# A change to a kernel

A Trainium2 kernel in Tile. Each change is traced through the code before it is run; then its result is given, and at the end why.

## The inputs

From the reference program:

~~~python
kernel_name = 'mk_adj_resnorm_d4_adj_256_a861c8'
~~~

The reference program's inputs, by name, type and shape:

~~~text
x: float32 [128, 64, 256]
adj: float32 [128, 64, 64]
nodemask: float32 [128, 64]
L0_gnn_weight: float32 [5, 256, 256]
L0_gnn_w_ih: float32 [768, 256]
L0_gnn_w_hh: float32 [768, 256]
L0_gnn_b_ih: float32 [768]
L0_gnn_b_hh: float32 [768]
L1_gnn_epsilon: float32 []
L1_gnn_W1: float32 [256, 1024]
L1_gnn_b1: float32 [1024]
L1_gnn_rms_weight: float32 [1024]
L1_gnn_W2: float32 [1024, 256]
L1_gnn_b2: float32 [256]
L3_gnn_W_w: float32 [256, 256]
L3_gnn_W_b: float32 [256]
L3_gnn_a_w: float32 [512]
L3_gnn_a_b: float32 [1]
~~~

## The kernel

This version passes the check below. Lines that stand in the diff are not repeated here, as marked.

~~~python
from collections import deque
from contextlib import ExitStack
import numpy as np
import concourse.bass as bass
import concourse.tile as tile
from concourse import mybir
from concourse.masks import make_identity
from concourse._compat import with_exitstack
F32 = mybir.dt.float32
I32 = mybir.dt.int32
AF = mybir.ActivationFunctionType
OP = mybir.AluOpType
P = 128
LN_EPS = 1e-5
RMS_EPS = 1e-6
MIN_NORM = 1e-15
MAX_ARG = float(np.float32(1 - 1e-7))
MAX_NORM = 1.0 - 0.004
SERIES_BELOW = 0.25
BANKS = 8
class Buf:
    def __init__(self, make, slot=None, bank=False):
        self.make, self.slot, self.bank = make, slot, bank
        self.ap, self.uses, self.left = None, [], 0
    def __getitem__(self, i):
        return self.tile()[i]
    def tile(self):
        if self.ap is None:
            self.ap = self.make()
        return self.ap
class Op:
    __slots__ = ("eng", "us", "run", "stream", "n", "need", "then", "at", "bufs", "opens")
    def __init__(self, eng, us, run, stream, n):
        self.eng, self.us, self.run, self.stream, self.n = eng, us, run, stream, n
# ... lines 35 to 41 stand in the diff
        self.ops = []
        self.streams.append(self.ops)
    def op(self, eng, us, run, w=(), r=()):
        o = Op(eng, us, run, len(self.streams) - 1, len(self.ops))
        before = set()
        for accesses, writes in ((r, False), (w, True)):
            for a in accesses:
                b, part = a if isinstance(a, tuple) else (a, None)
                if not b.uses and b.slot is not None:
                    ring = self.slots.setdefault(b.slot[0], deque(maxlen=b.slot[1]))
                    if len(ring) == b.slot[1]:
                        before.update(u[0] for u in ring[0].uses)
                    ring.append(b)
                for u, p, wr in b.uses:
                    if (wr or writes) and (p is None or part is None or p == part):
                        before.add(u)
        before.discard(o)
        touched = set()
        for accesses, writes in ((r, False), (w, True)):
            for a in accesses:
                b, part = a if isinstance(a, tuple) else (a, None)
                if b.bank and not b.uses:
                    o.opens = b
                b.uses.append((o, part, writes))
                if b not in touched:
                    touched.add(b)
                    b.left += 1
        o.bufs = [b for b in touched if b.bank]
        o.need = len(before)
# ... lines 71 to 76 stand in the diff
        banks = [0.0] * BANKS
        left = sum(len(ops) for ops in self.streams)
        first = 0
        while left:
            best = None
            for s in range(first, min(first + 5, len(queues))):
                for e, q in queues[s].items():
                    opened = False
                    for i, o in zip(range(self.AHEAD[e]), q):
                        if o.opens is not None and (opened or not banks):
                            opened = True
                            continue
                        if o.opens is not None and o.need:
                            opened = True
                        if o.need:
                            continue
                        t = max(clock[e], o.at, banks[0] if o.opens is not None else 0.0)
                        if best is None or (t, s, o.n) < best[0]:
                            best = (t, s, o.n), o
            (t, s, _), o = best
            queues[s][o.eng].remove(o)
            o.run()
            end = t + o.us
            clock[o.eng] = end
            if o.opens is not None:
# ... lines 102 to 112 stand in the diff
                first += 1
@with_exitstack
def kernel_body(
    ctx: ExitStack,
    tc: tile.TileContext,
    x: bass.AP,
    adj: bass.AP,
    nodemask: bass.AP,
    w_msg: bass.AP,
    w_ih: bass.AP,
    w_hh: bass.AP,
    b_ih: bass.AP,
    b_hh: bass.AP,
    epsilon: bass.AP,
    w1: bass.AP,
    b1: bass.AP,
    rms_w: bass.AP,
    w2: bass.AP,
    b2: bass.AP,
    att_w: bass.AP,
    att_b: bass.AP,
    a_w: bass.AP,
    a_b: bass.AP,
    out: bass.AP,
):
    nc = tc.nc
    B, N, D = x.shape
    L = w_msg.shape[0]
    H = w1.shape[1]
    assert 2 * N == P and D == 2 * P and H % P == 0 and B % 8 == 0
    NB = 4
    G = 2 * NB
    R = NB * P
    KD = D // P
# ... lines 147 to 153 stand in the diff
    small = ctx.enter_context(tc.tile_pool(name="small", bufs=2))
    psum = ctx.enter_context(tc.tile_pool(name="psum", bufs=BANKS, space=bass.MemoryType.PSUM))
    flow = Flow()
    quads = [slice(t * N, (t + 1) * N) for t in range(2)]
    def fixed(shape, name):
# ... lines 159 to 171 stand in the diff
        flow.op("DVE", 0.16 + 0.0011 * n, run, w, r)
    def act(n, run, w, r):
        flow.op("ACT", 0.16 + 0.001 * n, run, w, r)
    def pool(us, run, w, r=()):
        flow.op("POOL", us, run, w, r)
# ... lines 177 to 183 stand in the diff
    def tiles_of(t):
        return t.rearrange("p (b n) -> p b n", n=P)
    def over(t, n):
        return t.unsqueeze(1).to_broadcast([P, n, t.shape[-1]])
# ... lines 188 to 204 stand in the diff
    ones = const.tile([P, 1], F32, name="ones")
    nc.vector.memset(ones, 1.0)
    p_half = const.tile([P, NB], F32, name="p_half")
    nc.vector.memset(p_half, 0.5)
    m_half = const.tile([P, NB], F32, name="m_half")
    nc.vector.memset(m_half, -0.5)
    load(0)
    def gate_w(name):
        return fixed([P, KD, D], name)
    a12, na22, w_hn = gate_w("a12"), gate_w("na22"), gate_w("w_hn")
    a11, s1, s2, s3, s4, w_in = ([gate_w(f"{n}_{l}") for l in range(L)] for n in ("a11", "s1", "s2", "s3", "s4", "w_in"))
    wattT = gate_w("wattT")
    NV = 3 * KD
    NC = 2 * NV + 2 * KH
# ... lines 219 to 226 stand in the diff
            vecs[at:at + n, :], v.rearrange("(c p) -> c p", p=P)), [(vecs, at)])
        at += n
# ... lines 229 to 246 stand in the diff
    ps_c = bank("ps_cols")
    turn(lambda: nc.tensor.transpose(ps_c[:, :NC], vecs.tile(), ident[:NC, :NC]), [ps_c], [vecs, ident])
    dve(32, lambda: nc.vector.tensor_copy(cols.tile(), ps_c[:, :NC]), [cols], [ps_c])
    ps_n = bank("ps_nm")
    turn(lambda: nc.tensor.transpose(ps_n[:, :NBLK], nmr.tile(), ident[:NBLK, :NBLK]), [ps_n], [nmr, ident])
    dve(32, lambda: nc.vector.tensor_copy(nm.tile(), ps_n[:, :NBLK]), [nm], [ps_n])
    def halves():
        nc.vector.tensor_add(half_b[:, :2 * KD], cols[:, :2 * KD], cols[:, NV:NV + 2 * KD])
        nc.vector.tensor_copy(half_b[:, 2 * KD:], cols[:, NV + 2 * KD:2 * NV])
        nc.vector.tensor_scalar(half_b.tile(), half_b.tile(), 0.5, None, OP.mult)
    dve(300, halves, [half_b], [cols])
    def turned(src, nf, out_of):
        for i in range((nf + 3) // 4):
            n = min(4, nf - 4 * i)
            for k in range(KD):
                ps = bank("ps_w")
                raw = raw_of[src.tensor.name, i]
                for c in range(n):
                    turn(lambda ps=ps, raw=raw, c=c, k=k: nc.tensor.transpose(
                        ps[:, c * P:(c + 1) * P], raw[:, c, k * P:(k + 1) * P], ident.tile()), [ps], [raw, ident])
                out_of(i, k, ps)
    def hh_out(i, k, ps):
        if i == 0:
            dve(256, lambda: nc.vector.tensor_copy(a12[:, k, :], ps[:, :D]), [(a12, k)], [ps])
# ... lines 271 to 277 stand in the diff
    turned(w_hh, 3 * KD, hh_out)
    turned(w_ih, 3 * KD, ih_out)
    for l in range(L):
        ps = bank("ps_wmT")
        for e in range(KD):
            for k in range(KD):
# ... lines 284 to 293 stand in the diff
                for e in range(KD):
                    pe(n, lambda ps=ps, wmT=wmT, e=e, k=k, i=i, n=n: matmul(
                        ps[:, :n], wmT[:, e, k * P:(k + 1) * P], wihT[e][:, i * 512:i * 512 + n], e, KD),
                        [ps], [wmT, (wihT[e], i)])
                for dst, at in (((a11[l], 0), (a21, D)) if i == 0 else ((w_in[l], 0),)):
                    act(256, lambda ps=ps, k=k, dst=dst, at=at: nc.scalar.copy(dst[:, k, :], ps[:, at:at + D]),
                        [(dst, k)], [ps])
        def sums(e, us, l=l, a21=a21):
            v = nc.vector if e == "DVE" else nc.gpsimd
            for o, x0, x1 in ((s1[l], a21, na22), (s2[l], s1[l], a11[l]), (s3[l], a11[l], a21), (s4[l], a12, s2[l])):
                flow.op(e, us, lambda o=o, x0=x0, x1=x1: v.tensor_sub(o.tile(), x0.tile(), x1.tile()), [o], [x0, x1])
        sums("DVE", 0.7) if l == 0 else sums("POOL", 1.04)
    load(1)
    w1s = fixed([P, KD, H], "w1s")
    flow.op("ACT", 0.1, lambda: nc.scalar.dma_start(w1s.tile(), w1.rearrange("(k p) h -> p k h", p=P)), [w1s])
    w2s = fixed([P, KH, D], "w2s")
    flow.op("ACT", 0.1, lambda: nc.scalar.dma_start(w2s.tile(), w2.rearrange("(k p) d -> p k d", p=P)), [w2s])
    turned(att_w, KD, lambda i, k, ps: dve(256, lambda: nc.vector.tensor_copy(wattT[:, k, :], ps[:, :D]),
                                           [(wattT, k)], [ps]))
    def everywhere(v, n, name):
        t = fixed([P, n], name)
        flow.op("POOL", 0.8, lambda: nc.gpsimd.dma_start(
            t.tile(), bass.AP(tensor=v.tensor, offset=v.offset, ap=[[0, P], [1, n]])), [t])
        return t
    eps_c = everywhere(epsilon, 1, "eps_c")
    b2_r = everywhere(b2, D, "b2_r")
    wb_r = everywhere(att_b, D, "wb_r")
    a_r = everywhere(a_w, 2 * D, "a_r")
    ab_c = everywhere(a_b, 1, "ab_c")
    def bih(i):
        return cols[:, i:i + 1]
    def b1c(c):
        return cols[:, 2 * NV + c:2 * NV + c + 1]
    def rmsc(c):
        return cols[:, 2 * NV + KH + c:2 * NV + KH + c + 1]
    junk_d = fixed([P, D], "junk_d")
    junk_a = fixed([P, D], "junk_a")
    def group(g):
        s = g % NF
# ... lines 333 to 342 stand in the diff
            ps = bank("ps_T")
            for j in range(2):
                for c in range(KD):
                    turn(lambda j=j, c=c: nc.tensor.transpose(
                        ps[:, c * HR + j * P:c * HR + (j + 1) * P], src[:, 2 * n + j, c * P:(c + 1) * P], ident.tile()),
                        [ps], [(src, 2 * n + j)])
            act(512, lambda: nc.scalar.copy(dst[:, :, half(n)], blocks_of(ps.tile())), [(dst, n)], [ps])
        def rows_of(src, n):
            ps = bank("ps_hr")
            for j in range(2):
                for c in range(KD):
                    turn(lambda j=j, c=c: nc.tensor.transpose(
                        ps[:, j * D + c * P:j * D + (c + 1) * P],
                        src[:, c, (2 * n + j) * P:(2 * n + j + 1) * P], ident.tile()), [ps], [(src, n)])
            return ps
        def aggregate(dst, src, b0, n):
            ps = bank("ps_agg")
            for j in range(2):
                for c in range(KD):
                    pe(128, lambda j=j, c=c: matmul(
                        ps[:, c * HR + j * P:c * HR + (j + 1) * P], src[:, b0 + j, c * P:(c + 1) * P],
                        ed[:, 2 * n + j, :], 0, 1), [ps], [(src, b0 + j), ed])
            act(512, lambda: nc.scalar.copy(dst[:, :, half(n)], blocks_of(ps.tile())), [(dst, n)], [ps])
        def product(ps, w, v, first, last, r):
            for c in range(KD):
                for k in range(KD):
                    pe(256, lambda c=c, k=k: nc.tensor.matmul(
# ... lines 370 to 376 stand in the diff
                dve(256, lambda b=b: nc.vector.bn_stats(st[:, b, :], y[:, b, :]), [(st, b)], [(y, b)])
# ... lines 378 to 384 stand in the diff
                    [(o, b)], [(y, b), mv, rstd])
            return o
# ... lines 387 to 418 stand in the diff
                return t[0][:, t[1] * KD:(t[1] + 1) * KD, :]
            def minus(o, x0, x1, r):
                pool(1.04, lambda: nc.gpsimd.tensor_sub(view(o), x0(), x1()), [o], r)
            def of(t, n):
                return lambda: t[:, :, half(n)]
            def k_of(t, n):
                return lambda k: t[:, k, half(n)]
            def k_view(t):
                return lambda k: t[0][:, t[1] * KD + k, :]
            minus(t1, of(a, 1), of(a, 0), [a])
            minus(t2, of(h, 1), lambda: view(t1), [(h, 1), t1])
            minus(t3, of(h, 1), of(a, 1), [(h, 1), (a, 1)])
            minus(t4, lambda: view(t2), of(h, 0), [t2, (h, 0)])
            hnb = u("y", f"hnb{l}", (P, KD, R))
            for c in range(KD):
                ps = bank("p_hn")
                for k in range(KD):
                    pe(512, lambda ps=ps, c=c, k=k, h=h: matmul(
                        ps.tile(), w_hn[:, k, c * P:(c + 1) * P], h[:, k, :], k, KD), [ps], [w_hn, h])
# ... lines 438 to 447 stand in the diff
                for c in range(KD):
# ... lines 449 to 492 stand in the diff
            for j in range(2):
# ... lines 494 to 515 stand in the diff
            for k in range(KD):
                pe(512, lambda ps=ps, k=k, c=c: matmul(
                    ps.tile(), w1s[:, k, c * P:(c + 1) * P], agg[:, k, :], k, KD), [ps], [w1s, agg])
# ... lines 519 to 525 stand in the diff
                dve(512, lambda sq=sq: nc.vector.tensor_add(sqs.tile(), sqs.tile(), sq.tile()), [sqs], [sqs, sq])
        ps = bank("ps_ss")
        for b in range(NB):
            pe(1, lambda ps=ps, b=b: matmul(ps[:, b:b + 1], sqs[:, b * P:(b + 1) * P], ones, 0, 1), [ps], [sqs])
        ms, rms = tiny("ms"), tiny("rms")
        dve(4, lambda ps=ps: nc.vector.tensor_scalar(ms.tile(), ps[:, :NB], 1.0 / H, RMS_EPS, OP.mult, OP.add),
            [ms], [ps])
        pool(1.04, lambda: nc.gpsimd.tensor_tensor(rms.tile(), ms.tile(), m_half, OP.pow), [rms], [ms])
        ps_r = bank("ps_rms")
# ... lines 535 to 552 stand in the diff
                b = 2 * h + j
                for k in range(KH):
                    pe(256, lambda ps=ps, b=b, j=j, k=k: matmul(
                        ps[:, j * D:(j + 1) * D], hid[k][0][:, hid[k][1], b * P:(b + 1) * P], w2s[:, k, :], k, KH),
                        [ps], [hid[k], w2s])
# ... lines 558 to 569 stand in the diff
        dve(4, lambda: nc.vector.tensor_scalar(xn.tile(), xn.tile(), MIN_NORM, None, OP.max), [xn], [xn])
        dve(4, lambda: nc.vector.reciprocal(rn.tile(), xn.tile()), [rn], [xn])
        dve(4, lambda: nc.vector.tensor_scalar(xn.tile(), xn.tile(), MAX_ARG, None, OP.min), [xn], [xn])
        dve(4, lambda: nc.vector.tensor_scalar(fac.tile(), xn.tile(), -1.0, 1.0, OP.mult, OP.add), [fac], [xn])
        dve(4, lambda: nc.vector.reciprocal(fac.tile(), fac.tile()), [fac], [fac])
        dve(4, lambda: nc.vector.scalar_tensor_tensor(fac.tile(), xn.tile(), 1.0, fac.tile(), OP.add, OP.mult),
            [fac], [xn, fac])
        act(2600, lambda: nc.scalar.activation(fac.tile(), fac.tile(), AF.Ln), [fac], [fac])
        def series():
            nc.vector.tensor_mul(n2.tile(), xn.tile(), xn.tile())
            nc.vector.tensor_scalar(ser.tile(), n2.tile(), 1.0 / 13.0, None, OP.mult)
            for q in (11, 9, 7, 5, 3):
                nc.vector.scalar_tensor_tensor(ser.tile(), ser.tile(), 1.0 / q, n2.tile(), OP.add, OP.mult)
            nc.vector.tensor_scalar(ser.tile(), ser.tile(), 1.0, None, OP.add)
            nc.vector.tensor_scalar(near.tile(), xn.tile(), SERIES_BELOW, None, OP.is_lt)
        dve(1250, series, [n2, ser, near], [xn])
# ... lines 586 to 592 stand in the diff
        us = tiny("ss")
        sup = [bank("ps_sup") for _ in range(NB // 2)]
        for h in range(NB // 2):
            for j in range(2):
                b = 2 * h + j
                pe(256, lambda b=b, j=j, ps=sup[h]: matmul(
                    ps[:, j * D:(j + 1) * D], adjT[:, b, :], tan[:, b, :], 0, 1), [sup[h]], [adjT, (tan, b)])
            for j in range(2):
# ... lines 601 to 607 stand in the diff
        act(64, lambda: nc.scalar.activation(th.tile(), unb.tile(), AF.Tanh), [th], [unb])
        def onto_ball():
            nc.vector.tensor_mul(th.tile(), th.tile(), urn.tile())
            nc.vector.tensor_mul(un.tile(), th.tile(), un.tile())
            nc.vector.tensor_scalar(un.tile(), un.tile(), MIN_NORM, None, OP.max)
            nc.vector.reciprocal(un.tile(), un.tile())
            nc.vector.tensor_scalar(un.tile(), un.tile(), MAX_NORM, 1.0, OP.mult, OP.min)
            nc.vector.tensor_mul(th.tile(), th.tile(), un.tile())
        dve(4, lambda: nc.vector.reciprocal(urn.tile(), unb.tile()), [urn], [unb])
        dve(800, onto_ball, [th, un], [th, un, urn])
        y2 = rows("y", "y2")
        for b in range(NB):
# ... lines 620 to 629 stand in the diff
            pool(0.11, lambda h=h: nc.gpsimd.memset(ho[h][:, :, D:D + 1], 1.0), [(ho[h], 1)])
            for j in range(2):
                b = 2 * h + j
                for k in range(KD):
                    pe(256, lambda ps=ps, b=b, j=j, k=k: matmul(
                        ps[:, j * D:(j + 1) * D], agg[:, k, b * P:(b + 1) * P], wattT[:, k, :], k, KD),
                        [ps], [(agg, h), wattT])
            dve(512, lambda ps=ps, h=h: nc.vector.tensor_tensor(
                ho[h][:, :, :D], blocks_of(ps.tile()), over(wb_r.tile(), 2), OP.add), [(ho[h], 0)], [ps, wb_r])
            for j in range(2):
                b = 2 * h + j
# ... lines 641 to 652 stand in the diff
                lg[q], tiles_of(ps_e.tile())[q, :, q], ef[q, 1, :].unsqueeze(2).to_broadcast([N, NB, N]), OP.add),
                [(lg, t)], [ps_e, ef])
        act(256, lambda: nc.scalar.activation(lg.tile(), lg.tile(), AF.Exp, bias=ab_c.tile()), [lg], [lg, ab_c])
        for t in range(2):
            q = quads[t]
            dve(256, lambda q=q: nc.vector.tensor_mul(ed[q, :, q], lg[q], adjT[q, :, q]), [(ed, t)], [lg, adjT])
        y3 = rows("y", "y3")
        rd = tiny("rd")
        for b in range(NB):
            ps = bank("ps_att")
            pe(257, lambda ps=ps, b=b: matmul(ps[:, :D + 1], ed[:, b, :], ho[b // 2][:, b % 2, :], 0, 1),
               [ps], [ed, ho[b // 2]])
            dve(4, lambda ps=ps, b=b: nc.vector.reciprocal(rd[:, b:b + 1], ps[:, D:D + 1]), [(rd, b)], [ps])
# ... lines 666 to 672 stand in the diff
        group(g)
    flow.issue()
_INS = ['x', 'adj', 'nodemask', 'L0_gnn_weight', 'L0_gnn_w_ih', 'L0_gnn_w_hh', 'L0_gnn_b_ih', 'L0_gnn_b_hh',
        'L1_gnn_epsilon', 'L1_gnn_W1', 'L1_gnn_b1', 'L1_gnn_rms_weight', 'L1_gnn_W2', 'L1_gnn_b2',
        'L3_gnn_W_w', 'L3_gnn_W_b', 'L3_gnn_a_w', 'L3_gnn_a_b']
_OUTS = [((128, 64, 256), 'float32')]
def kernel(**inputs):
    import numpy as _np
    import concourse.bacc as _bacc
    import concourse.tile as _tile
    from concourse import mybir as _mybir
    from concourse.bass_utils import run_bass_kernel_spmd as _run
    nc = _bacc.Bacc("TRN2", target_bir_lowering=False, num_devices=1)
    arrays, args = {}, []
    for name in _INS:
        a = _np.ascontiguousarray(inputs[name])
        if a.ndim == 0:
            a = a.reshape(1)
        arrays[f"in_{name}_dram"] = a
        args.append(nc.dram_tensor(f"in_{name}_dram", a.shape, _mybir.dt.from_np(a.dtype), kind="ExternalInput").ap())
    for i, (shape, dtype) in enumerate(_OUTS):
        dt = _mybir.dt.from_np(_np.dtype(dtype))
        args.append(nc.dram_tensor(f"out_{i}_dram", shape, dt, kind="ExternalOutput").ap())
    with _tile.TileContext(nc) as tc:
        kernel_body(tc, *args)
    r = _run(nc, [arrays], core_ids=[0])
    got = tuple(r.results[0][f"out_{i}_dram"] for i in range(len(_OUTS)))
    return got[0]
~~~

## The check

Each version is built for the chip and then run in the instruction-level simulator with its race detector on. The run must end, and the outputs must be finite and agree with the reference within bounds. A version can fail by a data race, a semaphore race, a deadlock, NaN or inf, wrong values, a read of memory that it has not written, or a refusal by the build. The simulator fills memory that was never written with NaN and refuses most reads of bytes that still belong to an earlier tile. Tile gives a tile its slot at its first write; tiles of one tag take their slots in the order in which the code first writes them, while other ready work may be reordered; a deadlock over slots is found when the kernel is built.

## Change 1, to the kernel above

~~~diff
--- before.py
+++ after.py
@@ -35,7 +35,7 @@
         self.need, self.then, self.at, self.bufs, self.opens = 0, [], 0.0, (), None
 class Flow:
     AHEAD = {"PE": 32, "DVE": 10, "ACT": 10, "POOL": 4, "SP": 2}
-    HOP = 0.15
+    HOPS = {"from PE": 0.3, "to PE": 0.4, "else": 0.2}
     def __init__(self):
         self.streams, self.slots = [], {}
     def stream(self):
@@ -71,6 +71,10 @@
         for u in before:
             u.then.append(o)
         self.ops.append(o)
+    def hop(self, e, to):
+        if e == to:
+            return 0.0
+        return self.HOPS["from PE" if e == "PE" else "to PE" if to == "PE" else "else"]
     def issue(self):
         clock = dict.fromkeys(self.AHEAD, 0.0)
         queues = [{e: deque(o for o in ops if o.eng == e) for e in clock} for ops in self.streams]
@@ -102,11 +106,11 @@
                 banks.pop(0)
             for u in o.then:
                 u.need -= 1
-                u.at = max(u.at, end + (self.HOP if u.eng != o.eng else 0.0))
+                u.at = max(u.at, end + self.hop(o.eng, u.eng))
             for b in o.bufs:
                 b.left -= 1
                 if not b.left:
-                    banks.append(end + self.HOP)
+                    banks.append(end + self.hop(o.eng, "PE"))
                     banks.sort()
             left -= 1
             while first < len(queues) and not any(queues[first].values()):
@@ -147,7 +151,7 @@
     KH = H // P
     NG = B // G
     NBLK = B // 2
-    NF = 2
+    NF = 3
     HR = R // 2
     const = ctx.enter_context(tc.tile_pool(name="const", bufs=1))
     work = ctx.enter_context(tc.tile_pool(name="work", bufs=1))
@@ -159,13 +163,15 @@
         return Buf(lambda: const.tile(shape, F32, name=name))
     def bank(name):
         return Buf(lambda: psum.tile([P, 512], F32, tag="bank", name=name), bank=True)
+    def bufs(tag):
+        return 2 if tag == "h" else 1
     def unit(tag, s, name, shape=(P, R), bufs=1):
         t = f"{tag}{s}"
         return Buf(lambda: work.tile(list(shape), F32, tag=t, name=name, bufs=bufs), slot=(t, bufs))
     def matmul(o, lhsT, rhs, k, nk):
         nc.tensor.matmul(o, lhsT, rhs, start=(k == 0), stop=(k == nk - 1))
     def pe(n, run, w, r):
-        flow.op("PE", {512: 0.86, 256: 0.44, 257: 0.46, 128: 0.33}.get(n, 0.3), run, w, r)
+        flow.op("PE", {512: 0.86, 256: 0.435, 257: 0.44, 128: 0.23}.get(n, 0.3), run, w, r)
     def turn(run, w, r):
         flow.op("PE", 0.11, run, w, r)
     def dve(n, run, w, r):
@@ -177,7 +183,6 @@
     x_rows = x.rearrange("(g b t) n d -> g (t n) b d", b=NB, t=2)
     out_rows = out.rearrange("(g b t) n d -> g (t n) b d", b=NB, t=2)
     adj_blocks = adj.rearrange("(g b t) i j -> g t i b j", b=NB, t=2)
-    a_raw = [fixed([P, NB, P], f"a_raw{s}") for s in range(NF)]
     edge = [fixed([P, NB, P], f"edge{s}") for s in range(NF)]
     def blocks_of(t):
         return t.rearrange("p (b d) -> p b d", d=D)
@@ -188,17 +193,16 @@
     loads = {}
     def load(g):
         s = g % NF
-        xt = unit("x", s, f"x_{g}", (P, NB, D))
+        xt = unit("B", s, f"x_{g}", (P, NB, D))
         flow.op("SP", 4.0, lambda: nc.sync.dma_start(xt.tile(), x_rows[g]), [xt])
         for t in range(2):
             q = quads[t]
-            flow.op("SP", 3.0, lambda q=q, t=t: nc.sync.dma_start(a_raw[s][q, :, q], adj_blocks[g, t]),
-                    [(a_raw[s], t)])
+            flow.op("SP", 3.0, lambda q=q, t=t: nc.sync.dma_start(edge[s][q, :, q], adj_blocks[g, t]),
+                    [(edge[s], t)])
         loads[g] = xt
     flow.stream()
     for s in range(NF):
-        for t in (a_raw[s], edge[s]):
-            flow.op("POOL", 0.5, lambda t=t: nc.gpsimd.memset(t.tile(), 0.0), [t])
+        flow.op("POOL", 0.5, lambda t=edge[s]: nc.gpsimd.memset(t.tile(), 0.0), [edge[s]])
     ident_t = const.tile([P, P], F32, name="ident")
     make_identity(nc, ident_t)
     ident = Buf(lambda: ident_t)
@@ -219,8 +223,8 @@
     cols = fixed([P, NC], "cols")
     half_b = fixed([P, NV], "half_b")
     nm = fixed([P, NBLK], "nm")
-    vecs = unit("d", NF - 1, "vecs", (NC, P), 2)
-    nmr = unit("d", NF - 1, "nmr", (NBLK, P), 2)
+    vecs = fixed([NC, P], "vecs")
+    nmr = fixed([NBLK, P], "nmr")
     at = 0
     for v, n in ((b_ih, NV), (b_hh, NV), (b1, KH), (rms_w, KH)):
         flow.op("POOL", 0.8, lambda v=v, n=n, at=at: nc.gpsimd.dma_start(
@@ -229,18 +233,18 @@
     flow.op("POOL", 2.0, lambda: nc.gpsimd.dma_start(nmr.tile(), nodemask.rearrange("(k t) n -> k (t n)", t=2)), [nmr])
     S = NF - 1
     raw_of = {}
-    for src, eng, tags in ((w_hh, "SP", ("hT", "hT")), (w_ih, "ACT", ("xn", "xn")), (att_w, "ACT", ("t",))):
+    for src, eng, tags in ((w_hh, "SP", ("h", "h")), (w_ih, "ACT", ("A", "B")), (att_w, "ACT", ("adjT",))):
         nf = src.shape[0] // P
         q = {"SP": nc.sync, "ACT": nc.scalar}[eng]
         for i, tag in enumerate(tags):
             n = min(4, nf - 4 * i)
-            raw = unit(tag, S, f"raw_{src.tensor.name}{i}", (P, n, D), 2)
+            raw = unit(tag, S, f"raw_{src.tensor.name}{i}", (P, n, D), bufs(tag))
             flow.op(eng, 3.0 if eng == "SP" else 0.1, lambda raw=raw, src=src, i=i, n=n, q=q: q.dma_start(
                 raw.tile(), src.rearrange("(c p) d -> p c d", p=P)[:, 4 * i:4 * i + n, :]), [raw])
             raw_of[src.tensor.name, i] = raw
     wms = []
     for l in range(L):
-        wm = unit(("s1", "U", "V", "Z", "R")[l], S, f"wm{l}", (P, KD, D))
+        wm = unit("UVZRU"[l], S - l // 4, f"wm{l}", (P, KD, D))
         flow.op("ACT", 0.1, lambda wm=wm, l=l: nc.scalar.dma_start(
             wm.tile(), w_msg[l].rearrange("(k p) e -> p k e", p=P)), [wm])
         wms.append(wm)
@@ -271,7 +275,7 @@
             dve(256, lambda: nc.vector.tensor_scalar(na22[:, k, :], ps[:, D:], -1.0, None, OP.mult), [(na22, k)], [ps])
         else:
             dve(256, lambda: nc.vector.tensor_copy(w_hn[:, k, :], ps[:, :D]), [(w_hn, k)], [ps])
-    wihT = [unit(("x", "y")[k], S, f"wihT{k}", (P, 3 * D)) for k in range(KD)]
+    wihT = [unit(("agg", "y")[k], S, f"wihT{k}", (P, 3 * D)) for k in range(KD)]
     def ih_out(i, k, ps):
         n = 512 if i == 0 else D
         act(n, lambda: nc.scalar.copy(wihT[k][:, i * 512:i * 512 + n], ps[:, :n]), [(wihT[k], i)], [ps])
@@ -284,10 +288,10 @@
                 turn(lambda ps=ps, e=e, k=k, l=l: nc.tensor.transpose(
                     ps[:, (e * KD + k) * P:(e * KD + k + 1) * P], wms[l][:, k, e * P:(e + 1) * P], ident.tile()),
                     [ps], [wms[l], ident])
-        wmT = unit("hr", S, f"wmT{l}", (P, KD, D), 2)
+        wmT = unit("h", S, f"wmT{l}", (P, KD, D), 2)
         dve(512, lambda ps=ps, wmT=wmT: nc.vector.tensor_copy(
             wmT.tile(), ps.tile().rearrange("p (e d) -> p e d", d=D)), [wmT], [ps])
-        a21 = unit("d", S, f"a21_{l}", (P, KD, D), 2)
+        a21 = unit("AB"[l % 2], S, f"a21_{l}", (P, KD, D))
         for k in range(KD):
             for i, n in ((0, 2 * D), (1, D)):
                 ps = bank("ps_wmih")
@@ -333,10 +337,10 @@
         def tiny(name, shape=(P, NB), dt=F32):
             t = f"{name}{s}"
             return Buf(lambda: small.tile(list(shape), dt, tag=t, name=f"{name}_{g}"), slot=(t, 2))
-        def u(tag, name, shape=(P, R), bufs=1):
-            return unit(tag, s, f"{name}_{g}", shape, bufs)
-        def rows(tag, name, bufs=1):
-            return u(tag, name, (P, NB, D), bufs)
+        def u(tag, name, shape=(P, R)):
+            return unit(tag, s, f"{name}_{g}", shape, bufs(tag))
+        def rows(tag, name):
+            return u(tag, name, (P, NB, D))
         def half(n):
             return slice(n * HR, (n + 1) * HR)
         def feats_of(dst, src, n):
@@ -370,7 +374,7 @@
                         ps[:, c * HR:(c + 1) * HR], w[:, k, c * P:(c + 1) * P], v(k),
                         start=first and c == k == 0, stop=last and c == k == KD - 1, skip_group_check=True),
                         [ps], [w, r])
-        def layer_norm(y, name):
+        def layer_norm(y, tag, name):
             st, mv = tiny("st", (P, NB, 6)), tiny("mv", (P, NB, 2))
             ve, rstd = tiny("ve"), tiny("rstd")
             for b in range(NB):
@@ -378,7 +382,7 @@
                 dve(4, lambda b=b: nc.vector.bn_aggr(mv[:, b, :], st[:, b, :]), [(mv, b)], [(st, b)])
             pool(0.23, lambda: nc.gpsimd.tensor_scalar(ve.tile(), mv[:, :, 1], LN_EPS, None, OP.add), [ve], [mv])
             pool(1.04, lambda: nc.gpsimd.tensor_tensor(rstd.tile(), ve.tile(), m_half, OP.pow), [rstd], [ve])
-            o = rows("xn", f"x_{name}", 2)
+            o = rows(tag, f"x_{name}")
             for b in range(NB):
                 dve(256, lambda b=b: nc.vector.tensor_scalar(
                     o[:, b, :], y[:, b, :], mv[:, b, 0:1], rstd[:, b:b + 1], OP.subtract, OP.mult),
@@ -387,32 +391,31 @@
         if g >= 2:
             load(g)
         xt = loads.pop(g)
-        araw, ed = a_raw[s], edge[s]
+        ed = edge[s]
+        ps = bank("ps_adjT")
+        for b in range(NB):
+            turn(lambda ps=ps, b=b: nc.tensor.transpose(ps[:, b * P:(b + 1) * P], ed[:, b, :], ident.tile()),
+                 [ps], [ed])
+        adjT = u("adjT", "adjT", (P, NB, P))
+        dve(512, lambda ps=ps: nc.vector.tensor_copy(adjT.tile(), tiles_of(ps.tile())), [adjT], [ps])
         for t in range(2):
             q = quads[t]
-            dve(128, lambda q=q: nc.vector.tensor_scalar(ed[q, :, q], araw[q, :, q], 0.0, None, OP.not_equal),
-                [(ed, t)], [(araw, t)])
-        ps = bank("ps_adjT")
-        for b in range(NB):
-            turn(lambda ps=ps, b=b: nc.tensor.transpose(ps[:, b * P:(b + 1) * P], araw[:, b, :], ident.tile()),
-                 [ps], [araw])
-        adjT = u("adjT", "adjT", (P, NB, P))
-        dve(512, lambda ps=ps: nc.vector.tensor_copy(adjT.tile(), tiles_of(ps.tile())), [adjT], [ps])
-        hT = u("hT", "hT", (P, KD, R), 2)
-        agg = u("agg", "agg", (P, KD, R))
+            dve(128, lambda q=q: nc.vector.tensor_scalar(ed[q, :, q], ed[q, :, q], 0.0, None, OP.not_equal),
+                [(ed, t)], [(ed, t)])
+        hT = u("h", "hT", (P, KD, R))
         for n in range(2):
             feats_of(hT, xt, n)
         def gated(l, h):
+            agg = u("agg", f"agg{l}", (P, KD, R))
+            hr = rows("B", f"hr{l}") if l else xt
             for n in range(2):
                 if l:
-                    hr = u("hr", f"hr{l}_{n}", (P, 2, D), 2)
                     ps = rows_of(h, n)
-                    act(512, lambda ps=ps, hr=hr: nc.scalar.copy(hr.tile(), blocks_of(ps.tile())), [hr], [ps])
-                    aggregate(agg, hr, 0, n)
-                else:
-                    aggregate(agg, xt, 2 * n, n)
-            hN = u("hT", f"hT{l}", (P, KD, R), 2)
-            tA, tB = (u("xn", f"t{i}_{l}", (P, 2 * KD, HR), 2) for i in "ab")
+                    act(512, lambda ps=ps, n=n: nc.scalar.copy(hr[:, 2 * n:2 * n + 2, :], blocks_of(ps.tile())),
+                        [(hr, 2 * n), (hr, 2 * n + 1)], [ps])
+                aggregate(agg, hr, 2 * n, n)
+            hN = u("h", f"hT{l}", (P, KD, R))
+            tA, tB = (u(i, f"t{i}_{l}", (P, 2 * KD, HR)) for i in "AB")
             t1, t2, t3, t4 = (tA, 0), (tA, 1), (tB, 0), (tB, 1)
             a = agg
             def view(t):
@@ -438,10 +441,9 @@
                 act(512, lambda ps=ps, c=c, hnb=hnb: nc.scalar.activation(
                     hnb[:, c, :], ps.tile(), AF.Identity, bias=half_b[:, 2 * KD + c:2 * KD + c + 1], scale=0.5),
                     [(hnb, c)], [ps, half_b])
-            p1, pu, pv, pw = bank("p_r1"), bank("p_u"), bank("p_v"), bank("p_w")
+            p1, pu, pv, pw, p4 = bank("p_r0"), bank("p_u"), bank("p_v"), bank("p_w"), bank("p_r1")
             p_in = [bank("p_in"), bank("p_in")]
-            u1, uu, uv, uz = (u(t, f"{t}_{l}", (P, KD, HR)) for t in ("s1", "U", "V", "Z"))
-            ur = u("R", f"R_{l}", (P, KD, HR))
+            uu, uw, uz, ur = (u(t, f"{t}_{l}", (P, KD, HR)) for t in "UVZR")
             def plus(o, ps, x):
                 dve(512, lambda: nc.vector.tensor_add(o.tile(), blocks_of(ps.tile()), x.tile()), [o], [ps, x])
             def tanh_half(o, src, i, r):
@@ -449,44 +451,49 @@
                     act(256, lambda c=c: nc.scalar.activation(
                         o[:, c, :], src(c), AF.Tanh, bias=half_b[:, i * KD + c:i * KD + c + 1], scale=0.5),
                         [(o, c)], [r, half_b])
-            def new_state(n, r_, z_):
-                t = u("t", f"t{l}_{n}", (P, KD, HR), 2)
-                d = u("d", f"d{l}_{n}", (P, KD, HR), 2)
+            def inplace(o):
+                return lambda c: o[:, c, :]
+            def new_n(n, t):
                 dve(512, lambda: nc.vector.scalar_tensor_tensor(
-                    t.tile(), r_.tile(), 1.0, hnb[:, :, half(n)], OP.add, OP.mult), [t], [r_, hnb])
+                    t.tile(), t.tile(), 1.0, hnb[:, :, half(n)], OP.add, OP.mult), [t], [t, hnb])
                 dve(512, lambda: nc.vector.tensor_add(t.tile(), blocks_of(p_in[n].tile()), t.tile()), [t], [t, p_in[n]])
                 for c in range(KD):
                     act(256, lambda c=c: nc.scalar.activation(t[:, c, :], t[:, c, :], AF.Tanh, bias=bih(2 * KD + c)),
                         [(t, c)], [(t, c), cols])
-                dve(512, lambda: nc.vector.tensor_sub(d.tile(), h[:, :, half(n)], t.tile()), [d], [(h, n), t])
+                dve(512, lambda: nc.vector.tensor_sub(hN[:, :, half(n)], h[:, :, half(n)], t.tile()), [(hN, n)], [(h, n), t])
+            def new_state(n, t, z):
                 dve(512, lambda: nc.vector.scalar_tensor_tensor(
-                    d.tile(), z_.tile(), 1.0, d.tile(), OP.add, OP.mult), [d], [d, z_])
+                    hN[:, :, half(n)], z.tile(), 1.0, hN[:, :, half(n)], OP.add, OP.mult), [(hN, n)], [(hN, n), z])
                 dve(512, lambda: nc.vector.scalar_tensor_tensor(
-                    hN[:, :, half(n)], d.tile(), 0.5, t.tile(), OP.mult, OP.add), [(hN, n)], [d, t])
+                    hN[:, :, half(n)], hN[:, :, half(n)], 0.5, t.tile(), OP.mult, OP.add), [(hN, n)], [(hN, n), t])
             product(p1, a11[l], k_of(a, 0), True, False, (a, 0))
-            act(512, lambda: nc.scalar.copy(u1.tile(), blocks_of(p1.tile())), [u1], [p1])
+            act(512, lambda: nc.scalar.copy(uu.tile(), blocks_of(p1.tile())), [uu], [p1])
             product(p_in[0], w_in[l], k_of(a, 0), True, True, (a, 0))
             product(p1, a12, k_of(h, 0), False, True, (h, 0))
             tanh_half(ur, lambda c: p1[:, c * HR:(c + 1) * HR], 0, p1)
+            new_n(0, ur)
             product(pu, s2[l], k_view(t2), True, True, t2)
-            plus(uu, pu, u1)
+            plus(uu, pu, uu)
+            product(pw, s1[l], k_view(t1), True, True, t1)
+            plus(uw, pw, uu)
             product(pv, s3[l], k_view(t3), True, False, t3)
-            plus(uv, pv, uu)
+            plus(uz, pv, uw)
+            product(p4, s4[l], k_of(h, 1), True, True, (h, 1))
+            plus(uw, p4, uw)
+            tanh_half(uw, inplace(uw), 0, uw)
+            tanh_half(uz, inplace(uz), 1, uz)
             product(p_in[1], w_in[l], k_of(a, 1), True, True, (a, 1))
+            new_n(1, uw)
             product(pv, na22, k_view(t4), False, True, t4)
-            plus(uz, pv, uu)
-            tanh_half(uz, lambda c: uz[:, c, :], 1, uz)
-            new_state(0, ur, uz)
-            product(pw, s1[l], k_view(t1), True, False, t1)
-            plus(uv, pw, uv)
-            product(pw, s4[l], k_of(h, 1), False, True, (h, 1))
-            plus(uu, pw, uu)
-            tanh_half(uu, lambda c: uu[:, c, :], 0, uu)
-            tanh_half(uv, lambda c: uv[:, c, :], 1, uv)
-            new_state(1, uu, uv)
+            plus(uu, pv, uu)
+            tanh_half(uu, inplace(uu), 1, uu)
+            new_state(1, uw, uz)
+            new_state(0, ur, uu)
             return hN
         for l in range(L):
             hT = gated(l, hT)
+        xr = rows("agg", "xr")
+        flow.op("SP", 4.0, lambda: nc.sync.dma_start(xr.tile(), x_rows[g]), [xr])
         y0 = rows("y", "y0")
         for n in range(2):
             ps = rows_of(hT, n)
@@ -494,22 +501,23 @@
                 b = 2 * n + j
                 blk = g * NB + b
                 dve(256, lambda ps=ps, b=b, j=j, blk=blk: nc.vector.scalar_tensor_tensor(
-                    y0[:, b, :], ps[:, j * D:(j + 1) * D], nm[:, blk:blk + 1], xt[:, b, :], OP.mult, OP.add),
-                    [(y0, b)], [ps, xt, nm])
+                    y0[:, b, :], ps[:, j * D:(j + 1) * D], nm[:, blk:blk + 1], xr[:, b, :], OP.mult, OP.add),
+                    [(y0, b)], [ps, xr, nm])
         for t in range(2):
             q = quads[t]
             dve(256, lambda q=q: nc.vector.scalar_tensor_tensor(
                 ed[q, :, q], ident[q, q].unsqueeze(1).to_broadcast([N, NB, N]), eps_c[q], adjT[q, :, q],
                 OP.mult, OP.add), [(ed, t)], [eps_c, adjT])
-        x1 = layer_norm(y0, "n0")
+        x1 = layer_norm(y0, "A", "n0")
+        agg = u("agg", "aggm", (P, KD, R))
         for n in range(2):
             aggregate(agg, x1, 2 * n, n)
+        xb = rows("y", "xb")
+        pool(2.35, lambda: nc.gpsimd.tensor_tensor(xb.tile(), x1.tile(), over(b2_r.tile(), NB), OP.add), [xb], [x1, b2_r])
         hid = []
-        for i in range(KH // 4):
-            t = u("hT", f"hid{i}", (P, KD, R), 2)
+        for i, tag in enumerate(("h", "h", "B", "A")):
+            t = u(tag, f"hid{i}", (P, KD, R))
             hid += [(t, 0), (t, 1)]
-        for tag in ("hr", "t"):
-            hid += [(u(tag, f"hid_{tag}{i}", (P, 1, R), 2), 0) for i in range(2)]
         sqs = u("U", "sqs")
         for c in range(KH):
             ps = bank("ps_hid")
@@ -519,7 +527,7 @@
             hc = hid[c]
             act(512, lambda ps=ps, hc=hc, c=c: nc.scalar.activation(
                 hc[0][:, hc[1], :], ps.tile(), AF.Identity, bias=b1c(c)), [hc], [ps, cols])
-            sq = u("d", f"sq{c}", bufs=2) if c else sqs
+            sq = u("ZR"[c % 2], f"sq{c}") if c else sqs
             pool(1.04, lambda hc=hc, sq=sq: nc.gpsimd.tensor_mul(sq.tile(), hc[0][:, hc[1], :], hc[0][:, hc[1], :]),
                  [sq], [hc])
             if c:
@@ -535,18 +543,16 @@
         for b in range(NB):
             turn(lambda b=b: nc.tensor.transpose(
                 ps_r[:, b * P:(b + 1) * P], rms[:, b:b + 1].to_broadcast([P, P]), ident.tile()), [ps_r], [rms])
-        xb = rows("x", "xb")
-        pool(2.35, lambda: nc.gpsimd.tensor_tensor(xb.tile(), x1.tile(), over(b2_r.tile(), NB), OP.add), [xb], [x1, b2_r])
         for c in range(KH):
             hc = hid[c]
             dve(512, lambda hc=hc, c=c: nc.vector.scalar_tensor_tensor(
                 hc[0][:, hc[1], :], hc[0][:, hc[1], :], rmsc(c), ps_r.tile(), OP.mult, OP.mult), [hc], [hc, ps_r, cols])
-            th = u(("s1", "V", "Z")[c % 3], f"th{c}")
+            th = u("VZR"[c % 3], f"th{c}")
             act(512, lambda hc=hc, th=th: nc.scalar.activation(th.tile(), hc[0][:, hc[1], :], AF.Tanh, scale=0.5),
                 [th], [hc])
             dve(512, lambda hc=hc, th=th: nc.vector.scalar_tensor_tensor(
                 hc[0][:, hc[1], :], th.tile(), 1.0, hc[0][:, hc[1], :], OP.add, OP.mult), [hc], [hc, th])
-        y1 = rows("y", "y1")
+        y1 = xb
         for h in range(NB // 2):
             ps = bank("ps_o1")
             for j in range(2):
@@ -558,12 +564,12 @@
             for j in range(2):
                 b = 2 * h + j
                 dve(256, lambda ps=ps, b=b, j=j: nc.vector.scalar_tensor_tensor(
-                    y1[:, b, :], ps[:, j * D:(j + 1) * D], 0.5, xb[:, b, :], OP.mult, OP.add), [(y1, b)], [ps, xb])
-        x2 = layer_norm(y1, "n1")
+                    y1[:, b, :], ps[:, j * D:(j + 1) * D], 0.5, xb[:, b, :], OP.mult, OP.add), [(y1, b)], [ps, (xb, b)])
+        x2 = layer_norm(y1, "A", "n1")
         ss = tiny("ss")
         for b in range(NB):
             act(450, lambda b=b: nc.scalar.activation(junk_a.tile(), x2[:, b, :], AF.Square, accum_out=ss[:, b:b + 1]),
-                [(ss, b), junk_a], [(x2, b)])
+                [(ss, b)], [(x2, b)])
         xn, rn, fac, n2, ser = (tiny(t) for t in ("n", "rn", "fac", "n2", "ser"))
         near = tiny("near", dt=I32)
         pool(1.04, lambda: nc.gpsimd.tensor_tensor(xn.tile(), ss.tile(), p_half, OP.pow), [xn], [ss])
@@ -586,7 +592,7 @@
         dve(4, lambda: nc.vector.scalar_tensor_tensor(fac.tile(), fac.tile(), 0.5, rn.tile(), OP.mult, OP.mult),
             [fac], [fac, rn])
         dve(4, lambda: nc.vector.copy_predicated(fac.tile(), near.tile(), ser.tile()), [fac], [fac, near, ser])
-        tan = rows("x", "tan")
+        tan = rows("B", "tan")
         for b in range(NB):
             dve(200, lambda b=b: nc.vector.tensor_scalar(tan[:, b, :], x2[:, b, :], fac[:, b:b + 1], None, OP.mult),
                 [(tan, b)], [(x2, b), fac])
@@ -601,7 +607,7 @@
                 b = 2 * h + j
                 act(450, lambda b=b, j=j, ps=sup[h]: nc.scalar.activation(
                     junk_a.tile(), ps[:, j * D:(j + 1) * D], AF.Square, accum_out=us[:, b:b + 1]),
-                    [(us, b), junk_a], [sup[h]])
+                    [(us, b)], [sup[h]])
         un, unb, th, urn = tiny("n"), tiny("n2"), tiny("th"), tiny("rn")
         pool(1.04, lambda: nc.gpsimd.tensor_tensor(un.tile(), us.tile(), p_half, OP.pow), [un], [us])
         dve(4, lambda: nc.vector.tensor_scalar(unb.tile(), un.tile(), MIN_NORM, None, OP.max), [unb], [un])
@@ -620,10 +626,11 @@
             dve(256, lambda b=b, ps=sup[b // 2]: nc.vector.scalar_tensor_tensor(
                 y2[:, b, :], ps[:, (b % 2) * D:(b % 2 + 1) * D], th[:, b:b + 1], x2[:, b, :], OP.mult, OP.add),
                 [(y2, b)], [sup[b // 2], th, (x2, b)])
-        x3 = layer_norm(y2, "n2")
+        x3 = layer_norm(y2, "B", "n2")
+        agg = u("agg", "x3T", (P, KD, R))
         for n in range(2):
             feats_of(agg, x3, n)
-        ho = [u("hT", f"ho{h}", (P, 2, D + 1), 2) for h in range(NB // 2)]
+        ho = [u("h", f"ho{h}", (P, 2, D + 1)) for h in range(NB // 2)]
         ef = tiny("ef", (P, 2, NB))
         for h in range(NB // 2):
             ps = bank("ps_a")
@@ -641,12 +648,12 @@
                 for i in range(2):
                     dve(330, lambda b=b, i=i, h=h, j=j: nc.vector.scalar_tensor_tensor(
                         junk_d.tile(), ho[h][:, j, :D], 1.0, a_r[:, i * D:(i + 1) * D],
-                        OP.mult, OP.mult, accum_out=ef[:, i, b:b + 1]), [(ef, (i, b)), junk_d], [(ho[h], 0), a_r])
+                        OP.mult, OP.mult, accum_out=ef[:, i, b:b + 1]), [(ef, (i, b))], [(ho[h], 0), a_r])
         ps_e = bank("ps_e")
         for b in range(NB):
             turn(lambda b=b: nc.tensor.transpose(
                 ps_e[:, b * P:(b + 1) * P], ef[:, 0, b:b + 1].to_broadcast([P, P]), ident.tile()), [ps_e], [ef])
-        lg = u("s1", "lg", (P, NB, N))
+        lg = u("U", "lg", (P, NB, N))
         for t in range(2):
             q = quads[t]
             dve(256, lambda q=q: nc.vector.tensor_tensor(
@@ -666,7 +673,7 @@
             dve(256, lambda ps=ps, b=b: nc.vector.scalar_tensor_tensor(
                 y3[:, b, :], ps[:, :D], rd[:, b:b + 1], x3[:, b, :], OP.mult, OP.add),
                 [(y3, b)], [ps, (rd, b), (x3, b)])
-        o = layer_norm(y3, "n3")
+        o = layer_norm(y3, "A", "n3")
         flow.op("SP", 0.1, lambda: nc.sync.dma_start(out_rows[g], o.tile()), (), [o])
     for g in range(NG):
         flow.stream()
~~~

### Trace

1. The hunks, in order.
- `HOPS`, `hop`, `pe` costs: issue order only.
- `NF = 3`; `bufs(tag)` is 2 for "h", else 1.
- `a_raw` removed; adjacency is DMAed into `edge[s]`; `xt` moves to tag B.
- `vecs`, `nmr` become const tiles.
- Setup tiles retagged: raw w_hh h,h; raw w_ih A,B; raw att_w adjT; `wm` U,V,Z,R,U; `wihT` agg,y; `wmT` h; `a21` A/B.
- `layer_norm` takes a tag.
- `adjT` comes from `ed`, then `ed` is binarised in place.
- `gated`: fresh `agg`, `hr` in B, `tA`/`tB` in A/B, a fifth bank `p4`, new sum order, `hN` in place.
- `xr` reloads x; `xb` moves to y, `y1 = xb`; `hid`, `sq`, `th`, `tan`, `ho`, `lg` retagged; junk tiles leave the write lists.

2. SBUF space, per partition. Shapes: D=256, KD=2, R=512, HR=256. The old `hid` had KH//4·2+4 entries equal to KH, so KH=8, matching the four new tags ×2.
Per stream: h 2×4096, A, B, agg, y 4×4096, adjT, U, V, Z, R 5×2048, total 34816. Times 3 is 104448.
The old version per stream: x, agg, y 12 K, hT 8 K, xn 8 K, hr, d, t 12 K, adjT, s1, U, V, Z, R 12 K, 52 KiB, times 2 is 106496. Work shrinks by 2048.
Const: `a_raw`+`edge` 8192 falls to 6144; `vecs`, `nmr` add 1024. `small` gains one set of tiny tiles (about 15 tags × 2 × ≤96 B, roughly 1.5 KiB). Net change is below zero or near it, so space does not refuse the build.

3. Setup slot order with S=2. h2: raw0, raw1, then `wmT0` waits on raw0, whose readers are the w_hh transposes issued earlier. A2: raw w_ih0, then `a21_0`, `a21_2`, `a21_4`. B2: raw w_ih1, `a21_1`, `a21_3`. Each `a21` is read only by `sums` of its own l. If L=5, `wm4` goes to U1, unused before group 1. `wihT` 3072 B fits agg/y. Raw att_w is (P,2,256), 2048 B, in adjT2, read by `turned(att_w...)` before group 2. `load(0)`, `load(1)` use B0, B1; `load(2)` takes B2 after the setup users through the ring. No cycle here.

4. `edge`. The memset is registered before `load(0)`; a write with part None orders the DMA parts after it. Transposes read `[ed]` whole; the in-place `not_equal` writes `(ed,t)`, which `p is None` orders after those reads. Off-diagonal quadrants keep the memset zeros, since every later write is `ed[q, :, q]`. `load(g+3)` is registered after group g's uses and waits for them. The first DVE `adjT` copy holds raw values as before. Closed.

5. Tag B inside `gated`. l=0: `xt` is read by `feats_of` and `aggregate`, then `tB` (t3, t4) takes the slot after those readers. The old later read of `xt` now goes to `xr`. l=1: `hr1` waits for `tB` readers, the pv products of layer 0, which precede. Tag agg: `agg{l}` waits for readers of the previous one, all in the previous layer. Tag h: hT, hT0, hT1: `hT1` waits on hT, last read in layer 0. `h` is read by `new_n` while `hN` is the other slot.

6. Arithmetic. Let a0,a1,h0,h1 be halves; s1=a21+a22, s2=s1−a11, s3=a11−a21, s4=a12−s2, t1=a1−a0, t2=h1−t1, t3=h1−a1, t4=t2−h0.
Old: U=P1+s2·t2; z0=U+s3·t3+na22·t4; z1=U+s3·t3+s1·t1; r1=U+s1·t1+s4·h1.
New: `uu`=P1+s2·t2=U; `uw`=U+s1·t1; `uz`=uw+s3·t3=z1; `uw`+=s4·h1 gives r1; `uu`+=pv (s3·t3+na22·t4) gives z0. All four agree.
Does `uw` get overwritten before `plus(uz, pv, uw)` reads it? The write `plus(uw, p4, uw)` follows in registration and depends on that read. `uu` is rewritten after `plus(uw, pw, uu)` likewise. The read of pv's partial sum precedes the second product by the write-after-read edge; the hardware allows synchronised mid-group reads, by the Trainium skill's "PSUM — Partial Sum Buffer", and these products pass `skip_group_check=True`. The first product's `start` clears the bank's bits, c=1 overwrites, the second product accumulates.
State: `new_n` gives n in `t`, `hN`=h−n; `new_state` gives 0.5(z+1)(h−n)+n, pairing (1: uw, uz) and (0: ur, uu). Correct.

7. MLP section slots. `xr` in agg, read for `y0`; `aggm` follows. `xb` in y waits for `y0` readers, all in `layer_norm`. `hid0/1` in h: the last hT was read by `rows_of`. `hid2` in B. `hid3` in A waits for `x1` readers: `aggregate` and `xb`, which was moved up for this, so no cycle. `sqs` U; `sq1` R, `sq2` Z, `sq3` R, each read by its add. `th` V,Z,R rotate. `y1 = xb` is in place per block. `x2` in A follows `hid3`'s last matmul; `tan` B follows `hid2`; `y2` y; `x3` B after `tan`'s matmuls, while `x2` in A is read for `y2`. `x3T` agg; `ho` 2056 B in h; `lg` U; `o` A. The output DMA reads `o`; the next A tile of that stream waits through the ring.

8. Junk writes. Flow no longer orders the `junk_a`/`junk_d` writers, but the same tiles are still passed to the instructions, so Tile tracks them in issue order. Their content is never read; `accum_out` targets are separate.

9. PSUM: can bank slots deadlock? Flow counts free banks and issues a valid order of eight. Tile shares eight slots under one tag, first writes in issue order, and frees any released slot. When bank N is opened, at most seven others still have unissued uses, so one releases using only earlier-issued work.
Can `issue` itself stall with `best = None`? That needs all eight banks held by streams that wait for a new bank or for work behind such a wait. In `gated`, p1 is held until `tanh_half(ur)`, needing no new bank; `p_in[0]` until `new_n(0)`, needing `hnb` banks registered earlier; pu, pw, p4 free at their `plus`; pv is held across p4 and `p_in[1]` only by queue order. The `opened` guard blocks later openers behind a stalled one. With three live streams: `sup` two banks need no further bank; `ps_r` needs none. Holding-while-waiting is likely about 1–2 per stream, or 6 of 8. The reorder shortened the holds.
One gap: `p_in[1]` is opened before `new_n(1)`, which needs `uw` only, already computed. Window: `first + 5` covers setup plus groups; SP `AHEAD` is per stream, so `xr` blocks no other stream's load.

10. SP queue: the `xr` DMA waits on `agg` readers issued earlier, so it only delays later DMAs; it does not wait on them.

11. Weighing. Space shrinks, sums match, slot rings are acyclic. The remaining doubt is a stall in `issue` with three streams, which cannot be simulated fully by hand. The riskiest new access is the DMA into `edge[s]` with in-place binarising, closed by `if (wr or writes) and (p is None or part is None or p == part)`. The forecast is a pass.

Verdict before the run: it passes the check (chance of passing: 76 in 100).

### Result

The version failed with a data race.

~~~text
RaceCondition: Single-core race (core 0)
WRITE(aggm_0_1263) without proper synchronization with prior op READ(x3T_0_1273) which is PE instruction #511, but this WRITE is only synchronized with PE instructions through #502.
Prior Instruction I-1274 :  PE Matmult wait:S[DMAHW6_49]>=32 out=[dt.float32@ps_hid_1272_set:[[512, 128], [1, 512]]] in=[dt.float32@x3T_0_1273_set:[[1024, 128], [1, 512]], dt.float32@w1s_349_set:[[2048, 128], [1, 128]]] start_tensor_calc=True stop_tensor_calc=False tile_size=(128, 128) tile_position=(0, 0) 
Current Instruction I-1264 : ACT TensorCopy wait:S[PE_49]>=502 out=[dt.float32@aggm_0_1263_set:[[1024, 128], [512, 2], [1, 256]]] in=[dt.float32@ps_agg_1252_set:[[512, 128], [1, 512]]]  update:S[Activation_49]++1
~~~

## Trying a fix

ACT I-1264, copying `ps_agg` into `aggm_0`, waits for PE only through #502. PE #511, I-1274, reads `x3T_0` beside `w1s` and writes `ps_hid`. That product should read `aggm_0`. Its registration names `[w1s, agg]` while `agg` is `aggm`, but its lambda binds only `ps`, `k` and `c`. `flow.issue()` runs it after `group` has returned, when the added line `agg = u("agg", "x3T", (P, KD, R))` has rebound the name. The operand is therefore the unwritten x3T, which shares tag `agg0` and its one slot with `aggm`. Before the change one `agg` served both uses. A repair can fix the operand at registration; binding `agg=agg` there does so. `aggregate` and `feats_of` take `dst` as a parameter, `gated` has its own `agg`, and the `wattT` lambdas want the last value, so no other printed place slips.

~~~diff
--- before.py
+++ after.py
@@ -523,5 +523,5 @@
             ps = bank("ps_hid")
             for k in range(KD):
-                pe(512, lambda ps=ps, k=k, c=c: matmul(
+                pe(512, lambda ps=ps, k=k, c=c, agg=agg: matmul(
                     ps.tile(), w1s[:, k, c * P:(c + 1) * P], agg[:, k, :], k, KD), [ps], [w1s, agg])
             hc = hid[c]
~~~

The hidden-layer products now read `aggm`, the buffer whose uses Flow recorded, so `x3T` is first touched by its own transposes' copies, after those reads. The patch adds no tile, no bank and no edge, so space and issue order stay as they were. What remains is a fault later in the group or in the three-stream rotation that the early race hid; the printed slot lifetimes recount cleanly, which outweighs that. Chance of passing: 86 in 100.

The patched version passed the check.

The pass confirms that binding `agg=agg` removes the race and that no second fault stood behind it for this check; the patched version was not run on a chip. It is a cure: the products read the tile in their list, and no overlap or part of the change is given up. The forecast's "no edge" holds for Flow's edges; Tile now orders these products after the copies into `aggm`. The `wattT` lambdas still read `agg` unbound, which is right only while `x3T` stays its last value.

## Why change 1 failed

By Python's closure rule, a name that a lambda does not bind as a default is looked up when the lambda runs, while the read and write lists passed to `flow.op` are evaluated at once. The two can therefore name different tiles, and Flow then orders one tile while Tile tracks the other.

In the passing kernel `agg` was bound once per group, so late binding was harmless.

A chip could be harmed too (not run): the matmul can read those bytes before the copy lands, and the Trainium skill's "Trainium Architecture — The Big Picture" calls unsynchronised access by two engines a real hazard.

The trace in hindsight. Step 7 passed over the place: "`xr` in agg, read for `y0`; `aggm` follows", and later "`x3T` agg". It checked only the slot ring and assumed that each operation reads the tile named in its read list. Step 1 recorded "fresh `agg`" for `gated` only and left out the two new `agg = u("agg", ...)` lines in `group`. No step asked which object a deferred lambda sees when it runs, though the printed code showed it.

Step 11 therefore ranked `edge[s]` as the riskiest access wrongly. Step 9 has two slips that did not cause this failure. `new_n(1)` needs more than `uw`, since it also reads `hnb`, `h` and `p_in[1]`. The reorder shortened the holds of `pw` and `p_in[0]`, but `pv` is now held across `p4` as well as `p_in[1]`. The sums of step 2 recount correctly (34816, 104448, 106496). Its formula for KH also fits 6; KH=8 follows from the `w1s` row of 2048 in the message (KD·H = 2048, so H = 1024); the four tags give only KH ≤ 8. The trace named no second fault, and the patched version showed none.

To carry over. In a kernel that records lambdas and runs them later, a change that assigns a buffer name again in the same function calls for checking every earlier lambda or deferred nested function, changed or not, that uses the name without a default argument. Where its declared read and write lists name that buffer, the tile it touches at run time under the name must be the listed one.
